# A change to a kernel

A Trainium2 kernel in raw Bass. Each change is traced through the code before it is run; then its result is given, and at the end why.

## The inputs

From the reference program:

~~~python
kernel_name = 'mk_perceiver_d1_seqx_r4_3489e7'
~~~

The reference program's inputs, by name, type and shape:

~~~text
x: float32 [32, 32, 512]
ctx_512: float32 [32, 257, 128]
L0_xattn_Wq: float32 [2048, 512]
L0_xattn_w_kc_q: float32 [16, 128, 384]
L0_xattn_w_kc_kv: float32 [16, 128, 128]
L0_xattn_W_qr: float32 [16, 384, 64]
L0_xattn_W_kr: float32 [16, 128, 64]
L0_xattn_Wo: float32 [512, 2048]
L0_attn_ln_w: float32 [512]
L0_attn_ln_b: float32 [512]
L0_attn_W_in: float32 [512, 2576]
L0_attn_dt_bias: float32 [16]
L0_attn_A_log: float32 [16]
L0_attn_D: float32 [16]
L0_attn_norm_w: float32 [1024]
L0_attn_W_out: float32 [1024, 512]
L0_attn_fc1_w: float32 [512, 2048]
L0_attn_fc1_b: float32 [2048]
L0_attn_fc2_w: float32 [2048, 512]
L0_attn_fc2_b: float32 [512]
L0_ffn_gate_weight: float32 [8, 512]
L0_ffn_gate_w: float32 [8, 352, 512]
L0_ffn_up_w: float32 [8, 352, 512]
L0_ffn_down_w: float32 [8, 512, 352]
L0_ffn_sh_gate_w: float32 [704, 512]
L0_ffn_sh_up_w: float32 [704, 512]
L0_ffn_sh_down_w: float32 [512, 704]
~~~

## The kernel

This version passes the check below. Parts that the changes do not touch are left out, as marked.

~~~python
from contextlib import ExitStack
import concourse.bass as bass
from concourse import mybir
F32 = mybir.dt.float32
F32R = mybir.dt.float32r
U32 = mybir.dt.uint32
ALU = mybir.AluOpType
ACT = mybir.ActivationFunctionType
AX_X = mybir.AxisListType.X
P = 128
B, S, D = 32, 32, 512
L = 257
# ... lines 13 to 15 left out
HALF = 512
NHALF = TOK // HALF
BPT = P // S
H, K, CQ, R = 16, 128, 384, 64
# ... lines 20 to 22 left out
def wait(e, sem, value):
    if isinstance(value, int) and value <= 0:
        return
    e.wait_ge(sem, value)
# ... lines 27 to 30 left out
class Names:
    def __init__(self, nc, ctx, tag, side=None):
        self.nc, self.ctx, self.tag, self.side = nc, ctx, tag, side
    def sb(self, name, shape, dt=F32):
        return self.ctx.enter_context(self.nc.sbuf_tensor(f"{self.tag}_{name}", shape, dt, side=self.side))
    def sem(self, name):
        made = self.nc.alloc_semaphore(f"{self.tag}_{name}")
        SEMAPHORES.append(made)
        return made
# ... lines 40 to 47 left out
class Norm:
# ... lines 49 to 79 left out
    def rows(self, v, t):
        v.wait_ge(self.rstd_done, 1 + t // (TT // 2))
        v.tensor_scalar(self.xn[:, t, :], self.g["x"][:, ORDER[t], :], self.mv[:, t, 0:1], self.rstd[:, t, 0:1],
                        ALU.subtract, ALU.mult).then_inc(self.normed, 1)
    def low_part(self, v, t):
        toks = slice(t * P, (t + 1) * P)
        v.wait_ge(self.hi_done, t + 1)
        v.tensor_tensor(self.g["xT_lo"][:, :, toks], self.bank(t), self.g["xT_hi"][:, :, toks].bitcast(F32),
                        ALU.subtract).then_inc(self.lo_done, 1)
# ... lines 89 to 109 left out
    def high_part(self, act, t):
        act.wait_ge(self.transposed, t + 1)
        act.activation(self.g["xT_hi"][:, :, t * P:(t + 1) * P], self.bank(t), ACT.Copy).then_inc(self.hi_done, 1)
class AffineNorm:
# ... lines 114 to 132 left out
    def rows(self, v, i, r):
# ... lines 134 to 138 left out
        v.tensor_scalar(out, self.g["x"][:, t, :], self.mv[:, t, 0:1], self.rstd[:, t, r:r + 1],
                        ALU.subtract, ALU.mult).then_inc(done, 1)
# ... lines 141 to 157 left out
    def high_part(self, act, i):
        act.wait_ge(self.scaled_ok, DC * (i + 1))
        act.activation(self.columns("xT_hi", i), self.scaled, ACT.Copy).then_inc(self.hi_done, 1)
    def low_part(self, e, i):
        e.wait_ge(self.hi_done, i + 1)
        e.tensor_tensor(self.columns("xT_lo", i), self.scaled, self.columns("xT_hi", i).bitcast(F32), ALU.subtract).then_inc(self.lo_done, 1)
class TileNorm(Norm):
# ... lines 165 to 175 left out
    def rows(self, v, t):
        v.wait_ge(self.rstd_done, t + 1)
        v.tensor_scalar(self.xn[:, t, :], self.g["x"][:, t, :], self.mv[:, t, 0:1], self.rstd[:, t, 0:1],
                        ALU.subtract, ALU.mult).then_inc(self.normed, 1)
# ... lines 180 to 187 left out
    def high_part(self, act, t):
        act.wait_ge(self.transposed, t + 1)
        act.activation(self.columns("xT_hi", t), self.bank(t), ACT.Copy).then_inc(self.hi_done, 1)
    def low_part(self, v, t):
        v.wait_ge(self.hi_done, t + 1)
# ... lines 193 to 198 stand in the diff
def place_of(b):
    return (b + B // 2) % B
def attention_operands(g):
    halves = [g["xT_hi"][:, c, :] for c in range(DC)] + [g["xT_lo"][:, c, :] for c in range(2)]
# ... lines 203 to 205 left out
def heads_programs(nc, d, g, q, G_hi, G_lo, rows, cols):
    psum, x, xT_hi, xT_lo, ident = g["psum"], g["x"], g["xT_hi"], g["xT_lo"], g["ident"]
    NB, AB, XB, RB, KT, GB = 0, 1, 2, 4, 6, 7
    NP = H // 2
    BPP = B // NP
    with ExitStack() as ctx:
        n = Names(nc, ctx, "heads")
        norm = Norm(n, g, q[:, TT:2 * TT, :], loaded=g["x_loaded"], banks=(5, 6))
        wq = n.sb("wq", [P, 2, D])
        kcqT = n.sb("kcqT", [P, 2, QC, P])
        wkr = n.sb("wkr", [2 * R, P])
        kckv = n.sb("kckv", [P, 2, P])
        woT = n.sb("woT", [P, 2, D])
        last = q[:, 2 * TT:, (H - 2) * S:]
# ... lines 220 to 224 left out
        sinb, turn = (a[:].rearrange("p (c k) -> p c k", k=P) for a in (cols, rows))
        cosb = x[:, 3, 2 * P:4 * P].rearrange("p (c k) -> p c k", k=P)
        row, cosr, sinr, t2 = (raw[0:B, i, j, :] for i in range(2) for j in range(2))
        turned = rows[0:B, 0:P]
# ... lines 229 to 241 left out
        g_ready, g_hi_kept, g_kept = (n.sem(k) for k in ("g_ready", "g_hi_kept", "g_kept"))
# ... lines 243 to 246 left out
        kvT_ready, kvT_ok = n.sem("kvT_ready"), n.sem("kvT_ok")
        kv_out = [n.sem(f"kv_out{u}") for u in range(KVB)]
        first_lo, first_q_hi, first_q = n.sem("first_lo"), n.sem("first_q_hi"), n.sem("first_q")
        g["kv_out"] = kv_out
        loaded, rotated, turned_T, kept = n.sem("loaded"), n.sem("rotated"), n.sem("turned_T"), n.sem("kept")
        def gpsimd(pool):
# ... lines 253 to 256 left out
            for b in range(B):
# ... lines 258 to 274 left out
                pool.tensor_tensor(kvr, kvr, tailb[:, b // 2 % 2, b % 2:b % 2 + 1, :].to_broadcast([P, 2, P]),
                                   ALU.subtract).then_inc(rot, 1)
        def sync(sp):
# ... lines 278 to 287 left out
            def load_g(p):
                wait(sp, g_ready, 2 * p)
                sp.dma_start(kckv[:], d["kckv"][2 * p:2 * p + 2].rearrange("u p k -> p u k")).then_inc(g_in, 16)
                sp.dma_start(woT[:], d["woT"][2 * p * P:(2 * p + 2) * P, :].rearrange("(u k) j -> k u j", u=2)).then_inc(g_in, 16)
# ... lines 292 to 323 left out
            load_g(0)
# ... lines 325 to 328 left out
            for p in range(NP):
                contexts(BPP * p)
                if p + 2 < NP:
                    load_n(p + 2)
                contexts(BPP * p + 1)
                contexts(BPP * p + 2)
# ... lines 335 to 342 stand in the diff
                wait(pe, n_kept, p)
                for u in range(2):
                    for c in range(QC):
                        m = pe.matmul(psum[:, NB, u * R:(u + 1) * R], kcqT[:, u, c, :], wqr[:, u, c, :], start=(c == 0), stop=(c == QC - 1))
# ... lines 347 to 356 left out
            def fold_g(h):
                pe.wait_ge(g_in, 32 * (h // 2 + 1))
                wait(pe, g_kept, h)
                pe.matmul(psum[:, GB, :], kckv[:, h % 2, :], woT[:, h % 2, :], start=True, stop=True).then_inc(g_ready, 1)
            def features(p, half):
# ... lines 362 to 365 left out
                cols = slice(half * HALF, (half + 1) * HALF)
                for c in range(DC):
                    m = passes(pe, psum[:, RB + half, :], A_hi[:, c, :], A_lo[:, c, :], xT_hi[:, c, cols], xT_lo[:, c, cols],
                               c == 0, c == DC - 1)
                m.then_inc(r_ready, 1)
            def queries(p, half):
# ... lines 372 to 375 left out
                for i, (k, r) in enumerate(((k_hi, r_hi), (k_hi, r_lo), (k_lo, r_hi))):
                    for u in range(2):
                        own = slice(u * R, (u + 1) * R)
                        m = pe.matmul(psum[:, XB + u, :], k[own, p % 2, :], r[own, half, :], start=(i == 0), stop=(i == 2))
                m.then_inc(q_ready, 1)
            def turn_context(b):
# ... lines 382 to 384 left out
                wait(pe, kvT_ok, b)
                wait(pe, first_lo, min(b - (B - KEPT), 2))
# ... lines 387 to 410 left out
            fold_g(0)
            for p in range(NP):
                if p > 0:
                    features(p, 0)
                    if p + 1 < NP:
                        fold_n(p + 1)
                if p + 1 < NP:
                    turn_context(BPP * p)
                features(p, 1)
                if p + 1 == NP:
                    turn_context(BPP * p)
                turn_context(BPP * p + 1)
                if p + 1 < NP:
# ... lines 424 to 433 stand in the diff
                act.wait_ge(a_ready, p + 1)
                act.activation(A_hi[:], psum[:, AB, :].rearrange("p (c k) -> p c k", c=DC), ACT.Copy).then_inc(a_hi_kept, 1)
                act.wait_ge(a_in, 32 * (p + 1))
                act.activation(k_hi[:, p % 2, :], wkr[:], ACT.Copy).then_inc(k_hi_kept, 1)
            def keep_features(p, half):
                act.wait_ge(r_ready, 2 * p + half + 1)
                act.activation(r_hi[:, half, :], psum[:, RB + half, :], ACT.Copy).then_inc(r_hi_kept, 1)
            def keep_g(h):
                act.wait_ge(g_ready, h + 1)
                act.activation(G_hi[:, h * D:(h + 1) * D], psum[:, GB, :], ACT.Copy).then_inc(g_hi_kept, 1)
            def context_columns(b):
                act.wait_ge(kvT_ready, b + 1)
                act.activation(kvx[:, b % KVB, 1, :, :], psum[:, KT, 0:2 * P].rearrange("p (c k) -> p c k", k=P),
                               ACT.Copy).then_inc(kvT_ok, 1)
            def store_context(b):
                u = b % KVB
                act.wait_ge(kvT_ok, b + 1)
                act.dma_start(d["kv_all"][b], kvx[:, u, :, :, :].rearrange("p a c k -> p (a c k)")).then_inc(kv_out[u], 16)
            def first_columns(s):
                act.wait_ge(kvT_ready, turn_of(s) + 1)
                act.activation(kvT[:, s, 0, :], psum[:, KT, 0:2 * P], ACT.Copy).then_inc(kvT_ok, 1)
            def first_queries(s):
                act.wait_ge(q_kept[0], H)
                act.wait_ge(q_kept[1], H)
                act.activation(q_hi[:, s, :], q[:, place_of(s), :], ACT.Copy).then_inc(first_q_hi, 1)
            def keep_queries(p, half):
                act.wait_ge(q_ready, 2 * p + half + 1)
                act.activation(queries_of(2 * p, half), psum[:, XB, :].rearrange("p (g b s) -> p g b s", g=2, s=S), ACT.Copy).then_inc(q_kept[0], 1)
# ... lines 462 to 470 left out
            keep_g(0)
            for p in range(NP):
                if p > 0:
                    keep_features(p, 0)
                if p + 1 < NP:
# ... lines 476 to 478 left out
                if p + 1 < NP:
                    context_columns(BPP * p + 1)
                    store_context(BPP * p + 1)
                    keep_a(p + 1)
                else:
                    first_columns(0)
# ... lines 485 to 500 stand in the diff
        def vector(v):
            def keep_n(p):
                v.wait_ge(n_ready, p + 1)
                wait(v, a_ready, p)
                v.tensor_copy(N[:], psum[:, NB, 0:2 * R].rearrange("p (u r) -> p u r", u=2)).then_inc(n_kept, 1)
            def split_a(p):
                v.wait_ge(a_hi_kept, p + 1)
                v.tensor_tensor(A_lo[:], psum[:, AB, :].rearrange("p (c k) -> p c k", c=DC), A_hi[:].bitcast(F32),
                                ALU.subtract).then_inc(a_kept, 1)
                v.wait_ge(k_hi_kept, p + 1)
                v.tensor_tensor(k_lo[:, p % 2, :], wkr[:], k_hi[:, p % 2, :].bitcast(F32), ALU.subtract).then_inc(k_kept, 1)
            def split_features(p, half):
                v.wait_ge(r_hi_kept, 2 * p + half + 1)
                v.tensor_tensor(r_lo[:, half, :], psum[:, RB + half, :], r_hi[:, half, :].bitcast(F32), ALU.subtract).then_inc(r_kept, 1)
            def split_g(h):
                v.wait_ge(g_hi_kept, h + 1)
                own = slice(h * D, (h + 1) * D)
                v.tensor_tensor(G_lo[:, own], psum[:, GB, :], G_hi[:, own].bitcast(F32), ALU.subtract).then_inc(g_kept, 1)
# ... lines 519 to 521 left out
            def first_columns(s):
                v.wait_ge(kvT_ok, turn_of(s) + 1)
                v.tensor_tensor(kvT[:, s, 1, :], psum[:, KT, 0:2 * P], kvT[:, s, 0, :].bitcast(F32), ALU.subtract).then_inc(first_lo, 1)
            def first_queries(s):
                v.wait_ge(first_q_hi, s + 1)
                v.tensor_tensor(q_lo[:, s, :], q[:, place_of(s), :], q_hi[:, s, :].bitcast(F32), ALU.subtract).then_inc(first_q, 1)
# ... lines 528 to 538 left out
            for t in range(TT // 2):
                norm.rows(v, t)
# ... lines 541 to 549 left out
            for t in range(TT // 2, norm.LATE):
                norm.rows(v, t)
# ... lines 552 to 555 left out
            split_g(0)
            for p in range(NP):
                if p > 0:
                    split_features(p, 0)
                    if p + 1 < NP:
                        keep_n(p + 1)
                split_features(p, 1)
                if p + 1 < NP:
                    split_a(p + 1)
                else:
                    first_columns(0)
# ... lines 567 to 583 stand in the diff
    NJ = HS // P
    OH = H // BPT
    with ExitStack() as ctx:
        n = Names(nc, ctx, "att")
# ... lines 588 to 591 left out
        norm = AffineNorm(n, {**g, "xT_hi": xT2_hi, "xT_lo": xT2_lo}, 0, once, twice, scaled.rearrange("p (c k) -> p c k", k=P))
        kept = x[:, TT - KEPT:TT, :].rearrange("p u (a k) -> p u a k", a=2)
        low, total, last, scale = (n.sb(k, [P, 2, NJ]) for k in ("low", "total", "last", "scale"))
        cT_hi = n.sb("cT_hi", [P, 2, H, P], F32R)
        cT_lo = [n.sb("cT_lo", [P, H, P], F32R)[:], g["xT_lo"][:, 2:4, :].rearrange("p c (h k) -> p (c h) k", k=P)]
        S_ = n.sem
        rows_in, cols_in = S_("rows_in"), S_("cols_in")
        kv_hi_ok, kv_ok, kvT_hi_ok, kvT_ok = (S_(x) for x in ("kv_hi_ok", "kv_ok", "kvT_hi_ok", "kvT_ok"))
        q_hi_ok, q_ok = S_("q_hi_ok"), S_("q_ok")
        sc_ready, low_ok, exp_ok, last_ok, sum_ok, inv_ok, pr_ok = (S_(x) for x in (
            "sc_ready", "low_ok", "exp_ok", "last_ok", "sum_ok", "inv_ok", "pr_ok"))
        pt_ready, pt_hi_ok, pt_ok = (S_(x) for x in ("pt_ready", "pt_hi_ok", "pt_ok"))
        c_ready, c_hi_ok, c_ok, o_ready, o_ok = (S_(x) for x in ("c_ready", "c_hi_ok", "c_ok", "o_ready", "o_ok"))
        pr_far_ok = S_("pr_far_ok")
        stats_ok, wb_in, power_set = S_("stats_ok"), S_("wb_in"), S_("power_set")
        up_in, up_hi_ok, up_ok = S_("up_in"), S_("up_hi_ok"), S_("up_ok")
# ... lines 608 to 613 stand in the diff
        def scale_bank(s):
            return SC + 2 * ((s + 1) % 2)
        def rows_of(s):
            return kept[:, s, 0, :] if s < KEPT else rows[:]
        def columns_of(s):
            return kept[:, s, 1, :] if s < KEPT else cols[:]
        def scores_of(b, i):
            return psum[:, SC + 2 * (b % 2) + i, :].rearrange("p (j k) -> p j k", k=LM)
# ... lines 622 to 627 stand in the diff
                sp.wait_ge(kv_out[b % KVB], 16 * (b // KVB + 1))
                if s > KEPT:
                    sp.wait_ge(kvT_ok, s - DONE)
                sp.dma_start(cols[:], d["kv_all"][b, :, LM:2 * LM]).then_inc(cols_in, 16)
            def load_rows(s):
                if s > KEPT:
                    sp.wait_ge(kv_ok, s)
                sp.dma_start(rows[:], d["kv_all"][turn_of(s), :, 0:LM]).then_inc(rows_in, 16)
# ... lines 636 to 643 left out
            sp.wait_ge(kvT_ok, KEPT - DONE)
# ... lines 645 to 651 left out
            sp.dma_start(up.raw1[:], d["fc1"][0]).then_inc(up_in, 16)
        def gpsimd(pool):
            def rows_lo(b):
                p = b % 2
                pool.wait_ge(kv_hi_ok, b + 1)
                pool.tensor_tensor(kv[:, p, 1, :], rows_of(b), kv[:, p, 0, :].bitcast(F32), ALU.subtract).then_inc(kv_ok, 1)
            def columns_lo(b):
                p = b % 2
                pool.wait_ge(kvT_hi_ok, b + 1 - DONE)
                pool.tensor_tensor(kvT[:, p, 1, :], columns_of(b), kvT[:, p, 0, :].bitcast(F32), ALU.subtract).then_inc(kvT_ok, 1)
            def queries_lo(b):
                p = b % 2
                pool.wait_ge(q_hi_ok, b + 1 - DONE)
                pool.tensor_tensor(q_lo[:, p, :], q[:, place_of(b), :], q_hi[:, p, :].bitcast(F32), ALU.subtract).then_inc(q_ok, 1)
# ... lines 666 to 669 left out
            pool.wait_ge(heads.rot, B)
# ... lines 671 to 685 left out
        def tensor(pe):
            def scores(b):
                p = b % 2
                if b < DONE:
                    pe.wait_ge(heads.first_q, b + 1)
                    pe.wait_ge(heads.first_lo, b + 1)
                else:
                    pe.wait_ge(q_ok, b + 1 - DONE)
                    pe.wait_ge(kvT_ok, b + 1 - DONE)
                if b - 2 in EARLY:
                    pe.wait_ge(norm.scaled_ok, DC * (EARLY.index(b - 2) + 1))
                for i in range(2):
                    wait(pe, exp_ok, NJ * (b - 2) + 2 * i + 2)
                    for j in (2 * i, 2 * i + 1):
                        rows = slice(j * P, (j + 1) * P)
# ... lines 701 to 706 stand in the diff
                    pe.wait_ge((pr_ok, pr_far_ok)[i], b + 1)
                    for j in (2 * i, 2 * i + 1):
                        for c in range(2):
                            m = pe.transpose(psum[:, PT + c, j * P:(j + 1) * P], pr(b)[:, j, c * P:(c + 1) * P], ident[:])
                m.then_inc(pt_ready, 1)
            def context(b):
                p = b % 2
# ... lines 714 to 719 stand in the diff
                               c == 0, c == 1)
                m.then_inc(c_ready, 1)
# ... lines 722 to 728 stand in the diff
                    m = passes(pe, psum[:, OB, :], cT_hi[:, t % 2, h, :], cT_lo[t % 2][:, h, :], G_hi[:, h * D:(h + 1) * D],
                               G_lo[:, h * D:(h + 1) * D], h == 0, h == H - 1)
                if heads_now[-1] == H - 1:
                    m.then_inc(o_ready, 1)
            for s in range(B + 2 + BPT):
                t, k = divmod(s - BPT - 2, BPT)
                these = [OH * k + i for i in range(OH)]
                if s - 1 in EARLY:
                    pe.wait_ge(exp_ok, NJ * min(s, B))
# ... lines 738 to 743 stand in the diff
                    output(t, these[:OH // 2])
                if 0 <= s - 1 < B:
                    transpose_probs(s - 1)
                if t >= 0:
                    output(t, these[OH // 2:])
        def scalar(act):
            def queries_hi(b):
                wait(act, sc_ready, 2 * (b - 1))
                act.activation(q_hi[:, b % 2, :], q[:, place_of(b), :], ACT.Copy).then_inc(q_hi_ok, 1)
            def rows_hi(b):
                wait(act, rows_in, 16 * (b + 1 - KEPT))
                wait(act, c_ready, b - 1)
                act.activation(kv[:, b % 2, 0, :], rows_of(b), ACT.Copy).then_inc(kv_hi_ok, 1)
            def columns_hi(b):
                wait(act, cols_in, 16 * (b + 1 - KEPT))
                wait(act, sc_ready, 2 * (b - 1))
                act.activation(kvT[:, b % 2, 0, :], columns_of(b), ACT.Copy).then_inc(kvT_hi_ok, 1)
# ... lines 761 to 768 left out
            def probs_hi(b):
                act.wait_ge(pt_ready, b + 1)
                wait(act, c_ready, b)
                for c in range(2):
                    act.activation(pT_hi[:, c, :], psum[:, PT + c, :], ACT.Copy).then_inc(pt_hi_ok, 1)
            def context_hi(b):
                t, u = divmod(b, BPT)
                act.wait_ge(c_ready, b + 1)
# ... lines 777 to 784 stand in the diff
                        act.wait_ge(q_ok, 20 + 1 - DONE)
                    norm.scale(act, EARLY.index(s - 1), scale_bank(s))
                if s < B:
                    exponentials(s, 0)
                if 0 <= s - 2 < B:
# ... lines 790 to 802 left out
            act.activation(up.w1_hi[:, 0, :, :], up.raw1[:], ACT.Copy).then_inc(up_hi_ok, 1)
        def vector(v):
# ... lines 805 to 819 left out
            def probs_lo(b):
                for c in range(2):
                    v.wait_ge(pt_hi_ok, 2 * b + c + 1)
                    v.tensor_tensor(pT_lo[:, c, :], psum[:, PT + c, :], pT_hi[:, c, :].bitcast(F32),
                                    ALU.subtract).then_inc(pt_ok, 1)
            def context_lo(b):
                t, u = divmod(b, BPT)
                cols = slice(u * S, (u + 1) * S)
                v.wait_ge(c_hi_ok, b + 1)
                v.scalar_tensor_tensor(cT_lo[t % 2][:, :, cols], psum[:, CT, :].rearrange("p (h s) -> p h s", s=S), tailT[:, b:b + 1],
                                       cT_hi[:, t % 2, :, cols].bitcast(F32), ALU.add, ALU.subtract).then_inc(c_ok, 1)
            def keep_output(t):
                v.wait_ge(o_ready, t + 1)
                v.wait_ge(g["x_back"], 16 * (TT - 2))
# ... lines 834 to 845 stand in the diff
                    norm.rows(v, EARLY.index(s), 0)
                if s < B:
                    normalise(s, 0)
                if s in EARLY:
                    norm.rows(v, EARLY.index(s), 1)
# ... lines 851 to 856 left out
                if s == B + 2 + BPT - 1:
                    v.wait_ge(up_hi_ok, 1)
                    v.tensor_tensor(up.w1_lo[:, 0, :, :], up.raw1[:], up.w1_hi[:, 0, :, :].bitcast(F32), ALU.subtract).then_inc(up_ok, 1)
# ... lines 860 to 867 left out
def phase_opening(nc, heads, attention):
    with nc.Block() as block:
        @block.gpsimd
        def _(pool):
            heads.gpsimd(pool)
            attention.gpsimd(pool)
        @block.sync
        def _(sp):
            heads.sync(sp)
            attention.sync(sp)
        @block.tensor
        def _(pe):
            heads.tensor(pe)
            attention.tensor(pe)
        @block.scalar
        def _(act):
            heads.scalar(act)
            attention.scalar(act)
        @block.vector
        def _(v):
            heads.vector(v)
            attention.vector(v)
DI, HD, NST, NH, NX = 1024, 64, 64, 16, 4
# ... lines 891 to 906 left out
def scores(pe, g, front, t):
    feat, bank = front.feat, {0: 4, 1: 6}.get(t, 0)
    for m in range(2):
        for b in range(BPT):
            cols = slice(t * P + b * S, t * P + (b + 1) * S)
            for r in range(2):
                rows = slice(64 * r, 64 * (r + 1))
                i = pe.matmul(g["psum"][b * S:(b + 1) * S, bank + r, m * P:(m + 1) * P], feat[rows, B0 + m, cols],
                              feat[rows, C0 + REP * m:C0 + REP * (m + 1), cols], start=True, stop=True)
# ... lines 916 to 920 left out
    v.tensor_tensor(w, g["psum"][:, bank:bank + 2, 0:HALF // 2].rearrange("p r (m q) -> p m r q", m=2), w,
                    ALU.mult).then_inc(front.w_ok, 1)
# ... lines 923 to 925 left out
def project_programs(nc, n, d, g, mlp, feat, xt, bias, cumd, front):
    psum, xT_hi, xT_lo, ident = g["psum"], g["xT_hi"], g["xT_lo"], g["ident"]
# ... lines 928 to 950 left out
    def zero_slots(sp, part, parts):
        if part == 0:
            sp.wait_ge(zero_set, 1)
        for c in range(part, NT, parts):
            rows = d["slot_rows"][c * SLOTS:(c + 1) * SLOTS, :].rearrange("(a p) k -> p a k", p=P)
            sp.dma_start(rows, zeros.rearrange("p (o k) -> p o k", o=1).to_broadcast([P, SLOTS // P, D])).then_inc(zeroed, 16)
# ... lines 957 to 1001 left out
    def tensor(pe):
        def chunk(k, p):
            pe.wait_ge(w_ok, k + 1)
            for half in range(NHALF):
                bank = 2 * p + half
                wait(pe, f_kept, 2 * (k - 2) + half + 1)
                cols = slice(half * HALF, (half + 1) * HALF)
# ... lines 1009 to 1043 left out
    def split_hi(act, k, p):
        act.wait_ge(loaded[p], 16 * (k // 2 + 1))
        wait(act, f_ready, 2 * (k - 1))
        act.activation(w_hi[:, :, slot[p]], raw[:, :, slot[p]], ACT.Copy).then_inc(w_hi_ok, 1)
    def scalar_first(act):
# ... lines 1049 to 1052 left out
        act.activation(wx_hi[:], wx[:], ACT.Copy).then_inc(wx_hi_ok, 1)
    def scalar(act):
        def keep(k, p):
            for half in range(NHALF):
                act.wait_ge(f_ready, 2 * k + half + 1)
                act.activation(feat[:, k, half * HALF:(half + 1) * HALF], psum[:, 2 * p + half, :],
                               ACT.Silu if k >= Z0 else ACT.Copy).then_inc(f_kept, 1)
        for k in range(FEATS):
# ... lines 1061 to 1072 left out
            if k == 5:
                act.wait_ge(cumT_ready, 1)
                act.activation(cumT, psum[0:NH, TR:TR + NHALF, :], ACT.Copy).then_inc(cumT_ok, 1)
            if k - 5 in range(ZC):
# ... lines 1077 to 1081 left out
                act.activation(wo_hi[:, c, :], wo_raw, ACT.Copy, scale=nw[:, c:c + 1]).then_inc(wo_hi_ok, 1)
# ... lines 1083 to 1086 left out
    def split(v, k, p):
        v.wait_ge(w_hi_ok, k + 1)
        v.tensor_tensor(w_lo[:, :, slot[p]], raw[:, :, slot[p]], w_hi[:, :, slot[p]].bitcast(F32),
                        ALU.subtract).then_inc(w_ok, 1)
    def vector_first(v):
# ... lines 1092 to 1094 left out
        v.tensor_tensor(wx_lo[:], wx[:], wx_hi[:].bitcast(F32), ALU.subtract).then_inc(wx_ok, 1)
    def vector(v):
# ... lines 1097 to 1125 left out
        def keep_cum():
# ... lines 1127 to 1130 left out
            v.tensor_tensor(bias[:], lndt[:], sums, ALU.subtract).then_inc(cum_ok, 1)
        for t in range(TT):
            keep_dt(t)
        for k in range(2, FEATS):
# ... lines 1135 to 1139 left out
            if k - 7 in range(ZC):
                c = k - 7
                v.wait_ge(wo_hi_ok, c + 1)
                v.scalar_tensor_tensor(out=wo_lo[:, c, :], in0=wo_raw, scalar=nw[:, c:c + 1], in1=wo_hi[:, c, :].bitcast(F32),
                                       op0=ALU.mult, op1=ALU.subtract).then_inc(wo_ok, 1)
# ... lines 1145 to 1158 left out
def scan_programs(nc, ctx, far, d, g, feat, xt, front):
    psum, x = g["psum"], g["x"]
    SB, YB, OB = 0, 2, 6
# ... lines 1162 to 1206 left out
    def scalar(act):
        for t in range(TT):
            act.wait_ge(y_ok, t + 1)
            wait(act, o_ready, t - 1)
            act.activation(y_hi[:, t % 2, :, :], y[:], ACT.Copy).then_inc(yhi_ok, 1)
# ... lines 1212 to 1228 left out
    def vector(v):
# ... lines 1230 to 1236 left out
        def gated_lo(t):
            v.wait_ge(yhi_ok, t + 1)
            v.tensor_tensor(y_lo[:, t % 2, :, :], y[:], y_hi[:, t % 2, :, :].bitcast(F32), ALU.subtract).then_inc(ylo_ok, 1)
# ... lines 1240 to 1255 left out
    def tensor(pe):
# ... lines 1257 to 1260 left out
        def outputs(t):
# ... lines 1262 to 1264 left out
            for m in range(2):
                for r in range(2):
                    k = 2 * m + r
                    for b in range(BPT):
                        rows = slice(b * S, (b + 1) * S)
# ... lines 1270 to 1306 left out
def phase_mlp(nc, d, g, front, up, norm_rows, make_after):
    psum, x, xT_hi, xT_lo = g["psum"], g["x"], g["xT_hi"], g["xT_lo"]
    F, groups = MC * P, MG
    UP, DN = 0, 4
    with ExitStack() as ctx:
# ... lines 1312 to 1319 left out
        S_ = n.sem
# ... lines 1321 to 1332 left out
        after = make_after(n, own)
# ... lines 1334 to 1369 left out
        def _(act):
            def split(k, p):
                wait(act, dn_ready, TT * (k - 1))
                if not is_first(k):
                    act.wait_ge(in1, 16 * k)
                    act.activation(w1_hi[:, p, :, :], raw1[:], ACT.Copy).then_inc(w_hi_ok, 1)
                act.wait_ge(in2, 16 * (k + 1))
                act.activation(w2_hi[:, p, :, :], raw2[:], ACT.Copy).then_inc(w_hi_ok, 1)
            def half_step(k, p, half):
                for c in range(MC):
# ... lines 1380 to 1388 left out
                    act.activation(h_hi[:, c, half * HALF:(half + 1) * HALF], s1[:, m % 2, :], ACT.Copy).then_inc(hhi_ok, 1)
# ... lines 1390 to 1402 left out
        def _(v):
            def split(k, p):
# ... lines 1405 to 1408 left out
                if not is_first(k):
                    v.wait_ge(w_hi_ok, NWS * k)
                    v.tensor_tensor(w1_lo[:, p, :, :], raw1[:], w1_hi[:, p, :, :].bitcast(F32), ALU.subtract).then_inc(w_ok, 1)
                v.wait_ge(w_hi_ok, NWS * (k + 1) - 1)
                v.tensor_tensor(w2_lo[:, p, :, :], raw2[:], w2_hi[:, p, :, :].bitcast(F32), ALU.subtract).then_inc(w_ok, 1)
            def half_step(k, p, half):
                for c in range(MC):
                    m = half * MC + c
                    v.wait_ge(hhi_ok, U * k + m + 1)
                    v.tensor_tensor(h_lo[:, c, half * HALF:(half + 1) * HALF], s1[:, m % 2, :],
                                    h_hi[:, c, half * HALF:(half + 1) * HALF].bitcast(F32), ALU.subtract).then_inc(h_ok, 1)
# ... lines 1420 to 1441 left out
        def _(pe):
            def group(k, p):
                if not is_first(k):
                    pe.wait_ge(w_ok, NWS * (k + 1) - 1)
                for half in range(NHALF):
                    if is_first(k) and half == NHALF - 1:
                        pe.wait_ge(norm.lo_done, 1)
                    cols = slice(half * HALF, (half + 1) * HALF)
# ... lines 1450 to 1475 left out
SLOTS = P
# ... lines 1477 to 1482 left out
    before = far.sb("before", [P, NE, NE])
# ... lines 1484 to 1487 left out
def route_programs(n, far, d, g):
    psum, xT_hi, xT_lo = g["psum"], g["xT_hi"], g["xT_lo"]
    LTB, LB = 4, 6
    gw, gw_hi, gw_lo, before, steps_of, tile_no, earlier = far.route
# ... lines 1492 to 1512 left out
    def tensor_first(pe, half):
        pe.wait_ge(split, 2)
        cols = slice(half * HALF, (half + 1) * HALF)
# ... lines 1516 to 1537 left out
    def scalar_first(act):
        act.wait_ge(lgT_ready, NHALF)
        act.activation(lgT, psum[0:NE, LTB:LTB + NHALF, :], ACT.Copy).then_inc(lgT_ok, 1)
# ... lines 1541 to 1543 left out
    def vector_first(v):
# ... lines 1545 to 1547 left out
        v.tensor_tensor(gw_lo[:], gw[:], gw_hi[:].bitcast(F32), ALU.subtract).then_inc(split, 1)
# ... lines 1549 to 1640 left out
    far.rows = far.sb("rows", [P, TT, D])
# ... lines 1642 to 1644 left out
def phase_experts(nc, d, g, far, scan):
    psum, x = g["psum"], g["x"]
# ... lines 1647 to 1650 left out
    with ExitStack() as ctx:
# ... lines 1652 to 1660 left out
        rows, passed = far.rows, n.sb("passed", [P, 1])
        S_ = n.sem
# ... lines 1663 to 1718 left out
        def _(pool):
            def split(k):
# ... lines 1721 to 1728 left out
                def low(i):
                    pool.wait_ge(w_hi_ok, NW * (k - 2) + i + 1)
                    if i < 2:
                        pool.tensor_tensor(w1_lo[:, u, i, :, :], raw1[:, i, :, :], w1_hi[:, u, i, :, :].bitcast(F32),
                                           ALU.subtract).then_inc(w_ok, 1)
                    else:
                        pool.tensor_tensor(w2_lo[:, u, 0:2, :], raw2[:, 0:2, :], w2_hi[:, u, 0:2, :].bitcast(F32), ALU.subtract)
                        pool.tensor_tensor(w2_lo[0:WD[2], u, 2, :], raw2[0:WD[2], 2, :], w2_hi[0:WD[2], u, 2, :].bitcast(F32),
                                           ALU.subtract).then_inc(w_ok, 1)
# ... lines 1738 to 1746 left out
            for t in range(TT):
                for i in range(TOP):
                    pool.indirect_dma_start(d["slot_rows"], bass.IndirectOffsetOnAxis(ap=route.slot[:, i, t:t + 1], axis=0),
                                            rows[:, t, :], None).then_inc(scattered, 16)
# ... lines 1751 to 1770 left out
        def _(pe):
# ... lines 1772 to 1805 left out
            def up(j):
# ... lines 1807 to 1858 left out
        def _(act):
# ... lines 1860 to 1863 left out
            def hidden_hi(j):
                act.wait_ge(ht_ready, j + 1)
                wait(act, dn_ready, j)
                act.activation(hT_hi[:], psum[:, HB, 0:NC * P].rearrange("p (c k) -> p c k", k=P), ACT.Copy).then_inc(hhi_ok, 1)
            def rows_hi(r):
                act.wait_ge(xt_ready, r + 1)
                wait(act, u_ready, TT + r - 1)
                act.activation(tT_hi[:, r % 2, :, :], psum[:, XB, :].rearrange("p (c k) -> p c k", k=P), ACT.Copy).then_inc(xhi_ok, 1)
# ... lines 1872 to 1876 left out
            def split(k, i):
                piece_in(act, k, i)
                if i < 2:
                    act.activation(w1_hi[:, k, i, :, :], raw1[:, i, :, :], ACT.Copy).then_inc(first_hi, 1)
                else:
                    act.activation(w2_hi[:, k, 0:2, :], raw2[:, 0:2, :], ACT.Copy)
                    act.activation(w2_hi[0:WD[2], k, 2, :], raw2[0:WD[2], 2, :], ACT.Copy).then_inc(first_hi, 1)
# ... lines 1884 to 1911 left out
        def _(v):
# ... lines 1913 to 1917 left out
            def hidden_lo(j):
                v.wait_ge(hhi_ok, j + 1)
                v.tensor_tensor(hT_lo[:], psum[:, HB, 0:NC * P].rearrange("p (c k) -> p c k", k=P), hT_hi[:].bitcast(F32),
                                ALU.subtract).then_inc(hlo_ok, 1)
            def rows_lo(r):
                v.wait_ge(xhi_ok, r + 1)
                v.tensor_tensor(tT_lo[:, r % 2, :, :], psum[:, XB, :].rearrange("p (c k) -> p c k", k=P),
                                tT_hi[:, r % 2, :, :].bitcast(F32), ALU.subtract).then_inc(xlo_ok, 1)
# ... lines 1926 to 1945 left out
            def split(k, i):
                done = w_ok if k else first_ok
                v.wait_ge(first_hi, NW * k + i + 1)
                if i < 2:
                    v.tensor_tensor(w1_lo[:, k, i, :, :], raw1[:, i, :, :], w1_hi[:, k, i, :, :].bitcast(F32), ALU.subtract).then_inc(done, 1)
                else:
                    v.tensor_tensor(w2_lo[:, k, 0:2, :], raw2[:, 0:2, :], w2_hi[:, k, 0:2, :].bitcast(F32), ALU.subtract)
                    v.tensor_tensor(w2_lo[0:WD[2], k, 2, :], raw2[0:WD[2], 2, :], w2_hi[0:WD[2], k, 2, :].bitcast(F32),
                                    ALU.subtract).then_inc(done, 1)
# ... lines 1955 to 1994 left out
def second_columns(nc, ctx, tag):
    m = Names(nc, ctx, tag, side="right")
    xT_hi, xT_lo = m.sb("xT_hi", [P, DC, TOK], F32R), m.sb("xT_lo", [P, DC, TOK], F32R)
    up = Parts()
    up.w1_hi, up.w1_lo = m.sb("w1_hi", [P, 2, DC, MC * P], F32R), m.sb("w1_lo", [P, 2, DC, MC * P], F32R)
    up.raw1 = m.sb("raw1", [P, DC, MC * P])
    return xT_hi, xT_lo, up
def phase_rest(nc, d, g, edge, xT2_hi, xT2_lo, up):
    kept = ExitStack()
    with ExitStack() as mix:
# ... lines 2005 to 2008 left out
        front.wo_hi, front.wo_lo = a.sb("wo_hi", [P, ZC, D], F32R), a.sb("wo_lo", [P, ZC, D], F32R)
        front.nw, front.mask = a.sb("nw", [P, ZC]), a.sb("mask", [P, S])
        with ExitStack() as early:
            e = Names(nc, early, "early")
# ... lines 2013 to 2016 left out
        with ExitStack() as inner:
            second_columns(nc, inner, "kept")
            g["xT_hi"], g["xT_lo"] = xT2_hi, xT2_lo
            once, twice, scaled = (feat[:, 0, i * D:(i + 1) * D] if i < 2 else feat[:, 1, 0:D] for i in range(3))
            phase_mlp(nc, d, g, front, up, norm_rows=(once, twice, scaled.rearrange("p (c k) -> p c k", k=P)),
# ... lines 2022 to 2028 left out
def more_layout(w):
# ... lines 2030 to 2037 left out
    cols = np.array([[h * HD + i for h in pair for i in range(HD)] for pair in order])
    feats = [cp[:, c] for c in cols] + [bp[:, :P], bp[:, P:]] + [z[:, c] for c in cols]
    t = np.arange(P)
    mask = np.where((t[:, None] // S == t[None, :] // S) & (t[:, None] <= t[None, :]), 0.0, -1e30).astype(f32)
    per = lambda a: a[cols].T
    diagonal = np.zeros((P, NH, S), f32)
    diagonal[t, :, t % S] = w["L0_attn_D"]
    return {
# ... lines 2046 to 2053 left out
        "w_out": w["L0_attn_W_out"][cols],
        "fc1": w["L0_attn_fc1_w"].reshape(DC, P, MG, MC * P).transpose(2, 1, 0, 3),
        "fc1_b": w["L0_attn_fc1_b"].reshape(MG, MC, P).transpose(2, 0, 1),
        "fc2": w["L0_attn_fc2_w"].reshape(MG, MC, P, D).transpose(0, 2, 1, 3),
        "fc2_b": np.tile(w["L0_attn_fc2_b"], (P, 1)),
        "gate_weight": chunk_k(w["L0_ffn_gate_weight"].T),
        "before": np.tile((np.arange(NE)[None, :] < np.arange(NE)[:, None]).astype(f32)[None], (P, 1, 1)),
# ... lines 2061 to 2065 left out
        "ed": np.concatenate([w["L0_ffn_sh_down_w"].T.reshape(NSH, FE, D), w["L0_ffn_down_w"].transpose(0, 2, 1)]),
    }
def experts_in(routed, shared):
    import numpy as np
    a = np.concatenate([shared.reshape(NSH, FE, D), routed])
    return a.transpose(0, 2, 1).reshape(NEX, DC, P, FE).transpose(0, 2, 1, 3)
def build(nc, d):
    SEMAPHORES.clear()
    with ExitStack() as top:
        n = Names(nc, top, "all")
        d["tail_rows"] = nc.dram_tensor("tail_rows", [B, P], F32, kind="Internal").ap()
        d["kv_all"] = nc.dram_tensor("kv_all", [B, P, 4 * P], F32, kind="Internal").ap()
        d["slot_rows"], d["slot_out"] = (nc.dram_tensor(k, [NT * SLOTS, D], F32, kind="Internal").ap() for k in ("slot_rows", "slot_out"))
        g = {"psum": top.enter_context(nc.psum_tensor("psum", [P, 8, 512], F32)),
             "x": n.sb("x", [P, TT, D]), "ident": n.sb("ident", [P, P]), "stats": n.sb("stats", [P, TT, 6]),
# ... lines 2081 to 2083 left out
        edge = ExitStack()
        at_end = Names(nc, edge, "edge", side="right")
        g["wb"], g["power"] = at_end.sb("wb", [P, 2, DC]), at_end.sb("power", [P, 2])
        with ExitStack() as ctx:
            xT2_hi, xT2_lo, up = second_columns(nc, ctx, "second")
# ... lines 2089 to 2101 stand in the diff
def kernel(**inputs):
    import numpy as np
    import concourse.bacc as bacc
    from concourse.bass_utils import run_bass_kernel_spmd as run
    w = {k: np.asarray(v) for k, v in inputs.items()}
# ... lines 2107 to 2111 left out
    t = {
        "x": w["x"].reshape(TOK, D),
# ... lines 2114 to 2119 left out
        "kcqT": w["L0_xattn_w_kc_q"].transpose(0, 2, 1).reshape(H, QC, P, P).transpose(0, 2, 1, 3),
        "wqr": w["L0_xattn_W_qr"].reshape(H, QC, P, R).transpose(0, 2, 1, 3),
        "wkrT": w["L0_xattn_W_kr"].transpose(0, 2, 1),
        "kckv": w["L0_xattn_w_kc_kv"],
        "woT": w["L0_xattn_Wo"].T,
# ... lines 2125 to 2131 left out
    d["out"] = nc.dram_tensor("out", (TOK, D), F32, kind="ExternalOutput").ap()
    build(nc, d)
    r = run(nc, [arrays], core_ids=[0])
    return r.results[0]["out"].reshape(B, S, D)
~~~

## The check

Each version is built for the chip and then run in the instruction-level simulator with its race detector on. The run must end, and the outputs must be finite and agree with the reference within bounds. A version can fail by a data race, a semaphore race, a deadlock, NaN or inf, wrong values, a read of memory that it has not written, or a refusal by the build. The simulator fills memory that was never written with NaN and refuses most reads of bytes that still belong to an earlier tile.

## Change 1, to the kernel above

~~~diff
--- before.py
+++ after.py
@@ -193,6 +193,7 @@
         v.tensor_tensor(self.columns("xT_lo", t), self.bank(t), self.columns("xT_hi", t).bitcast(F32),
                         ALU.subtract).then_inc(self.lo_done, 1)
 KEPT = 4
+LATE_G = H // 2
 EARLY = (18, 20, 22, 24, 26, 30, 34)
 def turn_of(b):
     return (b - KEPT) % B
@@ -335,8 +336,8 @@
                 if p + 2 < NP:
                     load_a(p + 2)
                 contexts(BPP * p + 3)
-                if p + 1 < NP:
-                    load_g(p + 1)
+                if p % 2 == 0 and p + 2 < LATE_G:
+                    load_g(p // 2 + 1)
         def tensor(pe):
             def fold_n(p):
                 pe.wait_ge(n_in, 48 * (p + 1))
@@ -424,10 +425,10 @@
                     fold_a(p + 1)
                 if p > 0:
                     queries(p, 0)
-                    fold_g(2 * p)
                 turn_context(BPP * p + 2)
                 queries(p, 1)
-                fold_g(2 * p + 1)
+                if p + 1 < LATE_G:
+                    fold_g(p + 1)
                 turn_context(BPP * p + 3)
         def scalar(act):
             def keep_a(p):
@@ -485,16 +486,15 @@
                     first_columns(1)
                 if p > 0:
                     keep_queries(p, 0)
-                    keep_g(2 * p)
                 context_columns(BPP * p + 2)
                 if p + 1 < NP:
                     store_context(BPP * p + 2)
                 keep_queries(p, 1)
                 if p + 1 == NP:
                     first_queries(0)
-                keep_g(2 * p + 1)
-                if p + 1 == NP:
                     first_queries(1)
+                if p + 1 < LATE_G:
+                    keep_g(p + 1)
                 context_columns(BPP * p + 3)
                 if p + 1 < NP:
                     store_context(BPP * p + 3)
@@ -567,17 +567,17 @@
                     first_columns(1)
                 if p > 0:
                     keep_queries(p, 0)
-                    split_g(2 * p)
                 keep_queries(p, 1)
                 if p + 1 == NP:
                     first_queries(0)
-                split_g(2 * p + 1)
+                if p + 1 < LATE_G:
+                    split_g(p + 1)
             first_queries(1)
     made = Parts()
     made.gpsimd, made.sync, made.tensor, made.scalar, made.vector = gpsimd, sync, tensor, scalar, vector
     made.rot, made.kvT_ok, made.g_kept, made.kept, made.first_lo, made.first_q = rot, kvT_ok, g_kept, kept, first_lo, first_q
     return made
-def attention_programs(nc, d, g, q, G_hi, G_lo, rows, cols, xT2_hi, xT2_lo, up, heads):
+def attention_programs(nc, d, g, q, G_hi, G_lo, late_raw, rows, cols, xT2_hi, xT2_lo, up, heads):
     psum, x, ident, tailT = g["psum"], g["x"], g["ident"], g["tailT"]
     SC, PT, CT, OB = 0, 4, 6, 7
     LM = 2 * P
@@ -608,6 +608,16 @@
         def pair(t3, b, i):
             return t3[:, b % 2, 2 * i:2 * i + 2]
         DONE = 2
+        late_in, wide_in = S_("late_in"), [S_(f"wide_in{i}") for i in range((H - LATE_G) // 2)]
+        late_ready, late_hi_ok, late_ok = S_("late_ready"), S_("late_hi_ok"), S_("late_ok")
+        LATE_AT = ((0, 1), (2, 3), (4,), (5,), (6,), (7,))
+        NLATE = H - LATE_G
+        kckv, woT = (a[:, LATE_G * D:].rearrange("p (u j) -> p u j", j=D) for a in late_raw)
+        kckv = kckv[:, :, 0:P]
+        def late_bank(i):
+            return CT if i in (1, 3) else OB
+        def late_columns(i):
+            return slice((LATE_G + i) * D, (LATE_G + i + 1) * D)
         MOST = 2.0 ** 126
         def pr(b):
             return pr_odd[b // (B // 2)] if b % 2 else pr_even[:]
@@ -622,6 +632,10 @@
         def sync(sp):
             kv_out = g["kv_out"]
             KVB = len(kv_out)
+            sp.dma_start(kckv, d["kckv"][LATE_G:H].rearrange("u p k -> p u k")).then_inc(late_in, 16)
+            for i in range(0, NLATE, 2):
+                sp.dma_start(woT[:, i:i + 2, :], d["woT"][(LATE_G + i) * P:(LATE_G + i + 2) * P, :]
+                             .rearrange("(u k) j -> k u j", u=2)).then_inc(wide_in[i // 2], 16)
             sp.wait_ge(heads.rot, B)
             def load_columns(s):
                 b = turn_of(s)
@@ -701,6 +715,16 @@
                         m = passes(pe, scores_of(b, i)[:, j % 2, :], q_hi[:, p, rows], q_lo[:, p, rows],
                                    kvT[:, p, 0, :], kvT[:, p, 1, :], True, True)
                     m.then_inc(sc_ready, 1)
+            def late_fold(i):
+                if i == 0:
+                    pe.wait_ge(late_in, 16)
+                    pe.wait_ge(heads.g_kept, LATE_G)
+                if i == 1:
+                    pe.wait_ge(heads.kvT_ok, B)
+                    pe.wait_ge(heads.first_lo, 2)
+                pe.wait_ge(wide_in[i // 2], 16)
+                wait(pe, late_ok, i - 1 if i < 5 else i)
+                pe.matmul(psum[:, late_bank(i), :], kckv[:, i, :], woT[:, i, :], start=True, stop=True).then_inc(late_ready, 1)
             def transpose_probs(b):
                 wait(pe, pt_ok, 2 * b)
                 for i in range(2):
@@ -714,6 +738,8 @@
                 pe.wait_ge(kv_ok, b + 1)
                 pe.wait_ge(pt_ok, 2 * (b + 1))
                 wait(pe, c_ok, b)
+                if b == 0:
+                    pe.wait_ge(late_ok, 4)
                 for c in range(2):
                     keys = slice(c * P, (c + 1) * P)
                     m = passes(pe, psum[:, CT, :], kv[:, p, 0, keys], kv[:, p, 1, keys], pT_hi[:, c, :], pT_lo[:, c, :],
@@ -722,7 +748,7 @@
             def output(t, heads_now):
                 if heads_now[0] == 0:
                     if t == 0:
-                        pe.wait_ge(heads.g_kept, H)
+                        pe.wait_ge(late_ok, NLATE)
                     pe.wait_ge(c_ok, BPT * (t + 1))
                     wait(pe, o_ok, t)
                 for h in heads_now:
@@ -738,6 +764,9 @@
                     norm.transpose(pe, EARLY.index(s - 1), scale_bank(s))
                 if s < B:
                     scores(s)
+                if s < len(LATE_AT):
+                    for i in LATE_AT[s]:
+                        late_fold(i)
                 if 0 <= s - 2 < B:
                     context(s - 2)
                 if t >= 0:
@@ -777,8 +806,14 @@
                 wait(act, o_ready, t - 1)
                 act.activation(cT_hi[:, t % 2, :, u * S:(u + 1) * S], psum[:, CT, :].rearrange("p (h s) -> p h s", s=S),
                                ACT.Identity, bias=tailT[:, b:b + 1]).then_inc(c_hi_ok, 1)
+            def late_hi(i):
+                act.wait_ge(late_ready, i + 1)
+                act.activation(G_hi[:, late_columns(i)], psum[:, late_bank(i), :], ACT.Copy).then_inc(late_hi_ok, 1)
             act.wait_ge(heads.kvT_ok, B)
             for s in range(B + 2 + BPT):
+                if 0 <= s - 1 < len(LATE_AT):
+                    for i in LATE_AT[s - 1]:
+                        late_hi(i)
                 if s - 1 in EARLY:
                     if s - 1 == EARLY[0]:
                         act.wait_ge(wb_in, 16)
@@ -834,12 +869,19 @@
                 v.tensor_tensor(x[:, t, :], x[:, t, :], psum[:, OB, :], ALU.add).then_inc(o_ok, 1)
                 v.wait_ge(o_ok, t + 1)
                 v.bn_stats(g["stats"][:, t, :], x[:, t, :]).then_inc(stats_ok, 1)
+            def late_lo(i):
+                v.wait_ge(late_hi_ok, i + 1)
+                v.tensor_tensor(G_lo[:, late_columns(i)], psum[:, late_bank(i), :], G_hi[:, late_columns(i)].bitcast(F32),
+                                ALU.subtract).then_inc(late_ok, 1)
             v.wait_ge(heads.kept, 1)
             for s in range(B + 2 + BPT):
                 t, k = divmod(s - BPT - 2, BPT)
                 if s < B:
                     maxima(s, 0)
                     maxima(s, 1)
+                if 0 <= s - 1 < len(LATE_AT):
+                    for i in LATE_AT[s - 1]:
+                        late_lo(i)
                 if s in EARLY:
                     if s == EARLY[0]:
                         v.wait_ge(q_ok, 19 + 1 - DONE)
@@ -2089,13 +2131,15 @@
         with ExitStack() as ctx:
             a = Names(nc, ctx, "q")
             q = Names(nc, ctx, "queries", side="right").sb("q", [P, B, HS])
+            with ExitStack() as early:
+                late_raw = [Names(nc, early, "late").sb(k, [P, H * D]) for k in ("kckv", "woT")]
             G_hi, G_lo = a.sb("G_hi", [P, H * D], F32R), a.sb("G_lo", [P, H * D], F32R)
             rows, cols = a.sb("rows", [P, 2 * P]), a.sb("cols", [P, 2 * P])
             with ExitStack() as inner:
                 m = Names(nc, inner, "first")
                 g["xT_hi"], g["xT_lo"] = m.sb("xT_hi", [P, DC, TOK], F32R), m.sb("xT_lo", [P, DC, TOK], F32R)
                 heads = heads_programs(nc, d, g, q, G_hi, G_lo, rows, cols)
-                attention = attention_programs(nc, d, g, q, G_hi, G_lo, rows, cols, xT2_hi, xT2_lo, up, heads)
+                attention = attention_programs(nc, d, g, q, G_hi, G_lo, late_raw, rows, cols, xT2_hi, xT2_lo, up, heads)
                 phase_opening(nc, heads, attention)
         clear_semaphores(nc)
         phase_rest(nc, d, g, edge, xT2_hi, xT2_lo, up)
~~~

### Trace

1. The hunks, in order.
 - Constant: `LATE_G = H // 2` = 8.
 - heads sync: `load_g` runs only for even p with p + 2 < 8, as `load_g(p // 2 + 1)`. Touches kckv, woT, `g_in`, `g_ready`.
 - heads tensor: one `fold_g(p + 1)` per trip while p + 1 < 8. Bank 7 and `g_kept`.
 - heads scalar and vector: `keep_g(p + 1)` and `split_g(p + 1)` likewise; both `first_queries` now sit together on the scalar queue.
 - attention setup: `late_in`, four `wide_in`, `late_ready`, `late_hi_ok`, `late_ok`; views kckv [128, 8, 128] and woT [128, 8, 512] in the upper halves of `late_raw`.
 - attention sync: one kckv load, four woT loads, before the `heads.rot` wait.
 - attention tensor: `late_fold` for heads 8 to 15 into bank 6 or 7; `context(0)` waits `late_ok` 4; `output` waits `late_ok` 8 in place of `g_kept` 16.
 - attention scalar and vector: `late_hi`, `late_lo`, one trip later.
 - build: `late_raw` is allocated in `early`, released, then G_hi and G_lo are allocated.

2. heads counts. The first `fold_g(0)` stands before the loop; p = 0..6 gives folds 1..7 and p = 7 none, so `g_ready` and `g_kept` end at 8. Loads are 0, then 1, 2, 3 at p = 0, 2, 4. `fold_g(7)` waits `g_in` 32*(3+1) = 128, which four loads of 32 supply. `fold_g(4)` at p = 3 needs 96; `load_g(2)` is issued at p = 2.

3. Can `load_g` block the sync queue for ever? At p = 0 it waits `g_ready` 2, thus `fold_g(1)` at the end of PE's trip 0, which needs `g_in` 32 and `g_kept` 1 from `split_g(0)` ahead of the loop. At p = 4 it waits `g_ready` 6, and fold 5 is at the end of trip 4. The wait sits where the former one did, at fold p + 1 of the same trip. Overwrite of kckv and woT: `wait(sp, g_ready, 2 * p)` means every earlier fold has completed, and the next load's increments cannot mix with the previous ones.

4. Waits that left with the removed blocks. Scalar loses `g_ready` waits for folds 2p and 2p+1, vector the matching `g_hi_kept`, PE the matching `g_kept`. Was something else leaning on them? On scalar, `keep_queries(p, 1)` waits `q_ready` 2p+2, and PE completes matmuls in program order, so everything before `queries(p, 1)` is covered. `first_queries` keeps its own `q_kept` waits of 16 on both semaphores; the vector queue supplies its share in `keep_queries(7, 1)` before it waits for `first_q_hi`. On PE, `scores(0)` waits `first_q` 1 and `scores(1)` `first_q` 2, after both evacuations of banks 2 and 3. The waits inside `features` and `queries` are left out; nothing printed leans on the removed ones.

5. Alias. `late_raw` is two [128, 8192] fp32 tensors (32 KiB per partition each), and G_hi and G_lo match in size, order and side. After release, stack allocation gives the same bytes: kckv lies over G_hi columns 4096 on, woT over G_lo columns 4096 on. The peak stays 64 KiB per partition. A released handle still names its address; `xT2_hi` is used past its own ExitStack in the same way.

6. Do the loads overwrite live data? Heads now writes G columns h*512 only for h < 8, below 4096, and the DMAs write from 4096 on. No printed heads line puts other scratch in the upper half; lines 220 to 224 are left out.

7. Does `late_hi(i)` destroy an operand still needed? It writes G_hi slot 8+i, which holds kckv[:, i]; `act.wait_ge(late_ready, i + 1)` puts it after fold i, the only reader. `late_lo(i)` writes G_lo slot 8+i over woT[:, i], after `late_hi_ok` i+1, hence after fold i. Slots do not cross: `u` steps by D = 512 in both views. Fold i waits `late_in` (once, at i = 0, and PE is in order) and `wide_in[i // 2]` 16. Each of those semaphores has one DMA, so the full 16 means all data landed, as the Trainium skill's DMA page requires.

8. Bank 7. Fold 0 waits `heads.g_kept` 8, so `split_g(7)` has read it. Folds 2, 4, 5, 6, 7 use it too: fold 2 waits `late_ok` 1 (low 0 done), fold 4 waits 3 (low 2 done), folds 5, 6, 7 wait 5, 6, 7. `output(0)` first runs at s = 6 and waits 8, which all eight lows supply; late fold 7 is at s = 5.

9. Bank 6. The heads KT bank is the same one. Fold 1 waits `kvT_ok` 32 and `first_lo` 2, covering scalar and vector readers. Fold 3 waits `late_ok` 2, so low 1 is done. `context(0)` waits 4, so low 3 is done. The PSUM page of the Trainium skill says scalar and vector reads of one bank collide as well; `late_lo` waits `late_hi_ok`, so the pair on one bank is serial, and the next fold there waits for the low.

10. Is there a cycle at s = 1? PE: `scores(1)`, then fold 2 (needs low 0), fold 3 (needs low 1). Vector trip 1 does maxima(1), which need `scores(1)`, issued before the folds, then lows 0 and 1. Scalar trip 1 starts with highs 0 and 1, whose folds PE issued at s = 0. No backward edge appears.

11. Middle trip, s = 2: `scores(2)`, fold 4 (`late_ok` 3), `context(0)` (`late_ok` 4). Lows 2 and 3 are in vector trip 2 after maxima(2); highs 2 and 3 open scalar trip 2, fed by PE trip 1. At s = 5, fold 7 waits 7: low 6 is in vector trip 5, high 6 opens scalar trip 5, and fold 6 was in PE trip 4. Low 7 falls in trip 6, where `output(0)` waits for it after that trip's scores. The left-out scalar lines 761 to 768 and 790 to 802 hold no new waits.

12. At s = 0, fold 0 needs the sync queue past heads. The late loads are attention's first sync lines, and what precedes them serves heads work alone in the printed lines.

13. Operands: fp32 lhsT [128, 128] and rhs [128, 512], an output of one 2 KiB bank, `start=True, stop=True`, the same product as `fold_g`. woT row (8+i)*128+k lands on partition k, slot i, as before. Scalar and vector read PSUM and write SBUF; the vector op has one PSUM input. Eight semaphores are added; the total in use is not printed.

14. Weighing: no printed line yields a fault. The riskiest access is `late_hi` overwriting kckv through the alias, closed by `act.wait_ge(late_ready, i + 1)`; the hidden residue is scratch in the upper half of G. The forecast is a pass.

Verdict before the run: it passes the check (chance of passing: 82 in 100).

### Result

The version passed the check. It also gave the right result on a Trainium2 chip.

## Why change 1 passed

A near version failed with a semaphore race:

~~~text
SemaphoreRace: PE (I-1852) waits for semaphore $204 att_wide_in >= 16, which can be met by SP (I-911) (incremented it to 16) and also by SP (I-914) (incremented it to 64): on hardware the wait may pass after either.
~~~

From that version to this one:

~~~diff
--- before.py
+++ after.py
@@ -609,5 +609,5 @@
             return t3[:, b % 2, 2 * i:2 * i + 2]
         DONE = 2
-        late_in, wide_in = S_("late_in"), S_("wide_in")
+        late_in, wide_in = S_("late_in"), [S_(f"wide_in{i}") for i in range((H - LATE_G) // 2)]
         late_ready, late_hi_ok, late_ok = S_("late_ready"), S_("late_hi_ok"), S_("late_ok")
         LATE_AT = ((0, 1), (2, 3), (4,), (5,), (6,), (7,))
@@ -636,5 +636,5 @@
             for i in range(0, NLATE, 2):
                 sp.dma_start(woT[:, i:i + 2, :], d["woT"][(LATE_G + i) * P:(LATE_G + i + 2) * P, :]
-                             .rearrange("(u k) j -> k u j", u=2)).then_inc(wide_in, 16)
+                             .rearrange("(u k) j -> k u j", u=2)).then_inc(wide_in[i // 2], 16)
             sp.wait_ge(heads.rot, B)
             def load_columns(s):
@@ -723,5 +723,5 @@
                     pe.wait_ge(heads.kvT_ok, B)
                     pe.wait_ge(heads.first_lo, 2)
-                pe.wait_ge(wide_in, 16 * (i // 2 + 1))
+                pe.wait_ge(wide_in[i // 2], 16)
                 wait(pe, late_ok, i - 1 if i < 5 else i)
                 pe.matmul(psum[:, late_bank(i), :], kckv[:, i, :], woT[:, i, :], start=True, stop=True).then_inc(late_ready, 1)
~~~

The easiest place to break is the set of four late `woT` loads. The sync queue issues them back to back with no wait between them, while PE consumes them pair by pair.

The near version put all four on one `wide_in` and waited for `16 * (i // 2 + 1)`. Its message says that `>= 16` can be met by I-911 (incremented to 16) and also by I-914 (incremented to 64). I-914 is likely the last of the four loads. The wait therefore did not identify which load had landed.

The deciding rule stands in the message and on the Trainium skill's DMA page. A DMA's increments come from engines that finish independently, so a later DMA's early completions can fill an earlier one's count. The page asks for one semaphore per in-flight slot.

Here `.then_inc(wide_in[i // 2], 16)` and `pe.wait_ge(wide_in[i // 2], 16)` give each load its own semaphore, and only that load can bring it to 16. `late_in` likewise has a single DMA.

The SBUF alias holds as well. `late_hi` waits `late_ready` i + 1 before it overwrites `kckv`, and `late_lo` waits `late_hi_ok` i + 1 before it overwrites `woT`.

The trace in hindsight. The forecast was right. Step 7 decided it: `late_in` and each of the four `wide_in` semaphores have one DMA, so 16 means that load has landed. The near run shows what happens when that is lost. Step 14 names the alias as the riskiest access instead, and step 7 closes that too.

Steps 4, 6 and 12 touch left-out lines: the waits inside `features` and `queries`, possible scratch in the upper half of G, and the heads sync work before the late loads. The pass settles in the simulator that none of them hides a reported fault. The separate chip run gave the right result.

To carry over. When a change issues several DMAs without waits between them and a consumer waits for them one at a time, check that each load in flight has its own semaphore, since a running total on a shared one does not say which load landed.
